# Earlier rounding of the first half of the attention result on the scalar engine, and a loop-variable rename in the two FFN matmul helpers

A Trainium2 kernel in raw Bass, reviewed for correctness before it was run.

## The reference

~~~python
import numpy as np
import jax
import jax.numpy as jnp
def _softmax(x, axis=-1):
    return jax.nn.softmax(x, axis=axis)
def _gelu(x):
    return jax.nn.gelu(x, approximate=True)
def _silu(x):
    return jax.nn.silu(x)
def _sigmoid(x):
    return jax.nn.sigmoid(x)
def _layernorm(x, axis=-1, eps=1e-05):
    m = jnp.mean(x, axis=axis, keepdims=True)
    v = jnp.var(x, axis=axis, keepdims=True)
    return (x - m) / jnp.sqrt(v + eps)
def _scatter_add(tgt, idx, src, axis=0):
    return tgt.at[idx].add(src)
def _segment_sum(src, seg, n):
    return jax.ops.segment_sum(src, seg, n)
kernel_name = 'mk_xattn_ffn_d1_seqx_r4_5a5a89'
def setup_inputs(seed: int=0):
    np.random.seed(seed)
    _w = jnp.asarray
    def _rec_inputs():
        import jax
        import jax.numpy as jnp
        _rk = jax.random.key(seed)
        x = -0.0002928 + 1 * jax.random.normal(jax.random.fold_in(_rk, 1), (4, 512, 256), jnp.float32)
        _lenS = 512 - jax.random.randint(jax.random.fold_in(_rk, 7), (4,), 0, max(1, 512 // 4) + 1, jnp.int32)
        _lenS2 = 512 - jax.random.randint(jax.random.fold_in(_rk, 8), (4,), 0, max(1, 512 // 4) + 1, jnp.int32)
        _ctx_1024P = jax.random.normal(jax.random.fold_in(_rk, 11), (4, 16, 256), jnp.float32)
        _ctx_1024c = jax.random.dirichlet(jax.random.fold_in(_rk, 511), 0.3 * jnp.ones((16,), jnp.float32), (4, 512))
        _ctx_1024t = jnp.einsum('bsk,bkd->bsd', _ctx_1024c, _ctx_1024P)
        _ctx_1024t = _ctx_1024t * jax.lax.rsqrt(jnp.mean(jnp.square(_ctx_1024t)) + 1e-12) * 0.953939
        ctx_1024 = -1.39393e-06 + 0.999914 * (_ctx_1024t + 0.3 * jax.random.normal(jax.random.fold_in(_rk, 611), (4, 512, 256), jnp.float32))
        return (x, ctx_1024)
    x, ctx_1024 = _rec_inputs()
    def _L0_xattn_setup():
        import jax, jax.numpy as jnp
        import numpy as np
        D_MODEL = 256
        N_HEADS = 16
        D_HEAD = D_MODEL // N_HEADS
        WINDOW = 128
        def _heads(x):
            B, S, _ = x.shape
            return x.reshape(B, S, N_HEADS, D_HEAD).transpose(0, 2, 1, 3)
        key = jax.random.key(seed)
        ks = jax.random.split(key, 11)
        B, S = (1, 1024)
        s = 1.0 / np.sqrt(D_MODEL)
        return {'query': jax.random.normal(ks[0], (B, S, D_MODEL), jnp.float32), 'key': jax.random.normal(ks[1], (B, S, D_MODEL), jnp.float32), 'value': jax.random.normal(ks[2], (B, S, D_MODEL), jnp.float32), 'Wq': jax.random.normal(ks[3], (D_MODEL, D_MODEL), jnp.float32) * s, 'bq': jnp.zeros((D_MODEL,), jnp.float32), 'Wk': jax.random.normal(ks[4], (D_MODEL, D_MODEL), jnp.float32) * s, 'bk': jnp.zeros((D_MODEL,), jnp.float32), 'Wv': jax.random.normal(ks[5], (D_MODEL, D_MODEL), jnp.float32) * s, 'bv': jnp.zeros((D_MODEL,), jnp.float32), 'Wo': jax.random.normal(ks[6], (D_MODEL, D_MODEL), jnp.float32) * s, 'bo': jnp.zeros((D_MODEL,), jnp.float32)}
    _L0_xattn_all = _L0_xattn_setup()
    _L0_xattn_in = {k: v for k, v in _L0_xattn_all.items() if k in ('Wq', 'bq', 'Wk', 'bk', 'Wv', 'bv', 'Wo', 'bo')}
    del _L0_xattn_all
    def _L0_ffn_setup():
        import jax, jax.numpy as jnp
        import numpy as np
        def _binarize(w):
            alpha = jax.lax.stop_gradient(jnp.mean(jnp.abs(w), axis=1, keepdims=True))
            bw = alpha * jnp.sign(w)
            return w + jax.lax.stop_gradient(bw - w)
        key = jax.random.key(seed)
        k1, k2, k3, k4, k5 = jax.random.split(key, 5)
        D, H = (256, 1024)
        x = jax.random.normal(k1, (64, 196, D), dtype=jnp.float32)
        w1 = jax.random.normal(k2, (H, D), dtype=jnp.float32) * 0.02
        b1 = jax.random.normal(k3, (H,), dtype=jnp.float32) * 0.02
        w2 = jax.random.normal(k4, (D, H), dtype=jnp.float32) * 0.02
        b2 = jax.random.normal(k5, (D,), dtype=jnp.float32) * 0.02
        return {'x': x, 'w1': w1, 'b1': b1, 'w2': w2, 'b2': b2}
    _L0_ffn_all = _L0_ffn_setup()
    _L0_ffn_in = {k: v for k, v in _L0_ffn_all.items() if k in ('w1', 'b1', 'w2', 'b2')}
    del _L0_ffn_all
    return {'x': x, 'ctx_1024': ctx_1024, 'L0_xattn_Wq': _L0_xattn_in['Wq'], 'L0_xattn_bq': _L0_xattn_in['bq'], 'L0_xattn_Wk': _L0_xattn_in['Wk'], 'L0_xattn_bk': _L0_xattn_in['bk'], 'L0_xattn_Wv': _L0_xattn_in['Wv'], 'L0_xattn_bv': _L0_xattn_in['bv'], 'L0_xattn_Wo': _L0_xattn_in['Wo'], 'L0_xattn_bo': _L0_xattn_in['bo'], 'L0_ffn_w1': _L0_ffn_in['w1'], 'L0_ffn_b1': _L0_ffn_in['b1'], 'L0_ffn_w2': _L0_ffn_in['w2'], 'L0_ffn_b2': _L0_ffn_in['b2']}
def reference(x, ctx_1024, L0_xattn_Wq, L0_xattn_bq, L0_xattn_Wk, L0_xattn_bk, L0_xattn_Wv, L0_xattn_bv, L0_xattn_Wo, L0_xattn_bo, L0_ffn_w1, L0_ffn_b1, L0_ffn_w2, L0_ffn_b2):
    import jax
    import jax.numpy as jnp
    def _L0_xattn_ref(query, key, value, Wq, bq, Wk, bk, Wv, bv, Wo, bo):
        import jax, jax.numpy as jnp
        import numpy as np
        D_MODEL = 256
        N_HEADS = 16
        D_HEAD = D_MODEL // N_HEADS
        WINDOW = 128
        def _heads(x):
            B, S, _ = x.shape
            return x.reshape(B, S, N_HEADS, D_HEAD).transpose(0, 2, 1, 3)
        B, S, _ = query.shape
        q = _heads(query @ Wq.T + bq)
        k = _heads(key @ Wk.T + bk)
        v = _heads(value @ Wv.T + bv)
        scores = jnp.einsum('bhqd,bhkd->bhqk', q, k) / np.sqrt(D_HEAD).astype(np.float32)
        idx = jnp.arange(S)
        local = jnp.abs(idx[:, None] - idx[None, :]) <= WINDOW // 2
        scores = jnp.where(local[None, None, :, :], scores, -jnp.inf)
        attn = jax.nn.softmax(scores, axis=-1)
        ctx = jnp.einsum('bhqk,bhkd->bhqd', attn, v)
        ctx = ctx.transpose(0, 2, 1, 3).reshape(B, S, D_MODEL)
        return ctx @ Wo.T + bo
    def _L0_ffn_ref(x, w1, b1, w2, b2):
        import jax, jax.numpy as jnp
        import numpy as np
        def _binarize(w):
            alpha = jax.lax.stop_gradient(jnp.mean(jnp.abs(w), axis=1, keepdims=True))
            bw = alpha * jnp.sign(w)
            return w + jax.lax.stop_gradient(bw - w)
        bw1 = _binarize(w1)
        h = jnp.einsum('bsd,hd->bsh', x, bw1) + b1
        h = jax.nn.gelu(h, approximate=False)
        bw2 = _binarize(w2)
        out = jnp.einsum('bsh,dh->bsd', h, bw2) + b2
        return out
    x = x + _L0_xattn_ref(_layernorm(x, axis=-1), ctx_1024, ctx_1024, L0_xattn_Wq, L0_xattn_bq, L0_xattn_Wk, L0_xattn_bk, L0_xattn_Wv, L0_xattn_bv, L0_xattn_Wo, L0_xattn_bo)
    x = x + _L0_ffn_ref(_layernorm(x, axis=-1), L0_ffn_w1, L0_ffn_b1, L0_ffn_w2, L0_ffn_b2)
    return x
_drawn_inputs = setup_inputs
def setup_inputs(seed=0):
    import zlib
    import numpy as np
    out = dict(_drawn_inputs(seed))
    spreads = {'L0_xattn_bq': (0.0, 0.377),
     'L0_xattn_bk': (0.0, 0.8),
     'L0_xattn_bv': (0.0, 0.1),
     'L0_xattn_bo': (0.0, 0.1)}
    factors = {'L0_ffn_b1': 8.0, 'L0_ffn_b2': 3.376}
    for name, (base, spread) in spreads.items():
        noise = np.random.default_rng([zlib.crc32(name.encode()), seed]).standard_normal(out[name].shape)
        drawn = base * np.exp(spread * noise) if base else spread * noise
        out[name] = jnp.asarray(drawn.astype(out[name].dtype))
    for name, factor in factors.items():
        out[name] = (out[name] * factor).astype(out[name].dtype)
    return out
~~~

## The kernel before

This version passed the check below.

Parts that the change does not touch are left out, as marked.

~~~python
from contextlib import ExitStack
import concourse.bass as bass
from concourse import mybir
ALU = mybir.AluOpType
ACT = mybir.ActivationFunctionType
AX = mybir.AxisListType
F32 = mybir.dt.float32
F32R = mybir.dt.float32r
BF16 = mybir.dt.bfloat16
P = 128
B, S, D = 4, 512, 256
H, DH = 16, 16
F = 1024
REACH = 64
EPS = 1e-5
BIG = 3.0e38
C = D // P
TT = S // P
FC = F // P
QB = 32
NB = S // QB
WB = 2 * REACH // QB + 1
WIN = WB * QB
UNITS = 4
HU = H // UNITS
PER_BANK = 3
NWIN = UNITS * NB
STEPS = -(-NWIN // PER_BANK)
AHEAD = 3
RING = 6
TPAD = REACH // QB
TJ = NB + 2 * TPAD
SCALE = DH ** -0.5
C_IDENT, C_QUAD, C_HEAD, C_DELTA, C_EDGE = 0, 128, 256, 264, 296
C_END = C_EDGE + 2 * QB
# ... lines 36 to 38 left out
def runs_of(t):
    out = []
    for u, j, slot in windows_of(t):
        if out and out[-1][0] == u:
            out[-1][2] += 1
        else:
            out.append([u, j, 1, slot])
    return out
def finished_blocks(t):
    out = []
    for u, j, n, _ in runs_of(t):
        before = max(0, j - TPAD)
        after = NB if j + n == NB else max(0, j + n - TPAD)
        if after > before:
            out.append((u, before, after))
# ... lines 54 to 63 left out
HALF = S // 2
def bank_uses(prefetch, attention=True, weights=False):
    next_scores = [(("scores of next", t), t) for t in range(AHEAD)]
    if not attention:
        return Banks([(("k", 0), 3), (("k", 1), 4), (("v", 0), 5), (("v", 1), 0), (("norm1_t", 0), 1),
                      (("norm1_t", 1), 2), (("q", 0), 3), (("q", 1), 4), ("bias_out", 7)] + next_scores)
    names = []
    for t in range(AHEAD, STEPS):
        names.append((("scores", t), t % RING))
        for u in range(UNITS):
# ... lines 74 to 82 left out
    names += [(("norm2_t", n), (3, 4)[n % C]) for n in range(C)]
    names += [(("norm2_t", C + n), ((3, 4) if prefetch else (0, 1))[n]) for n in range(C)]
    names += [(("hidden", n), (5, 3, 4)[n % 3]) for n in range(FC if prefetch else 2 * FC)]
    return Banks(names + [(("ffn_out", i), 6 + i) for i in range(2)])
def hidden_pieces(last):
    if last:
        return [(n, n % FC, slice(HALF * (n // FC), HALF * (n // FC + 1))) for n in range(2 * FC)]
    return [(n, n, slice(0, S)) for n in range(FC)]
SECOND_AT = 2
DVE_OWN = 60
def xattn_ffn_kernel(nc, x, ctx_t, wq_t, wk_t, wv_t, wo_t, w1_t, w2_t, cols, rows, consts, out):
    START, FIRST = bank_uses(True, attention=False), bank_uses(True, weights=True)
    LOOP, LAST = bank_uses(True), bank_uses(False)
    with ExitStack() as ctx:
        def sb(name, shape, dt=F32):
            return ctx.enter_context(nc.sbuf_tensor(name, shape, dt))
        def sem(name):
            return ctx.enter_context(nc.semaphore(name))
        bank = [ctx.enter_context(nc.psum_tensor(f"bank{i}", [P, 512], F32)) for i in range(8)]
# ... lines 102 to 106 left out
        w1 = raw[:, 0:C * F].rearrange("p (c n) -> p c n", c=C)
        w2 = raw[:, C * F:].rearrange("p (c n) -> p c n", c=FC)
        hid = raw[:, 0:3 * S].rearrange("p (i s) -> p i s", i=3)
        x1_b2 = raw[:, 3 * S:5 * S].rearrange("p (t d) -> p t d", t=TT)
        y = raw[:, 5 * S:7 * S].rearrange("p (t d) -> p t d", t=TT)
        w_hi = sb("w_hi", [P, 4, C, D], F32R)
        w_lo = sb("w_lo", [P, 4, C, D], F32R)
        sign1 = sb("sign1", [P, C, F], F32R)
        sign2 = sb("sign2", [P, FC, D], F32R)
        alpha1 = sb("alpha1", [P, FC])
        alpha2 = sb("alpha2", [P, D])
        col = sb("col", [P, 3 * C + FC])
        bo_row = sb("bo_row", [P, D])
        b2_row = sb("b2_row", [P, D])
# ... lines 121 to 157 left out
        norm2 = sb("norm2", [P, TT, D])
        n2_hi = sb("n2_hi", [P, C, S], F32R)
        n2_lo = sb("n2_lo", [P, C, S], F32R)
        hid_hi = sb("hid_hi", [P, 3, S], F32R)
        hid_lo = sb("hid_lo", [P, 3, S], F32R)
        norm1_hi, norm1_lo = n2_hi, n2_lo
        ctx_hi, ctx_lo = hid_hi[:, 0:C, :], hid_lo[:, 0:C, :]
        const_loaded = sem("const_loaded")
        x_loaded = sem("x_loaded")
# ... lines 167 to 190 left out
        n2_hi_ready = sem("n2_hi_ready")
        hid_hi_ready, hid_lo_ready = sem("hid_hi_ready"), sem("hid_lo_ready")
        y_ready = sem("y_ready")
        def part(tile_ap, offset, *dims):
            return bass.AP(tile_ap.tensor, tile_ap.offset + offset, [tile_ap.ap[0], *dims])
        def uses_before(plan, b, name):
            if name[0] == "scores" and name[1] < AHEAD:
                name = ("scores of next", name[1])
                if plan is FIRST:
                    plan = START
                else:
                    plan, b, name = of_last_row(plan, b, name)
            i, n = plan.place[name]
# ... lines 204 to 219 left out
        class Own:
            def __init__(self, eng, done):
                self.eng, self.done, self.base, self.n = eng, done, 0, 0
            def mark(self, ins):
                self.n += 1
                return ins.then_inc(self.done, 1)
            def wait(self):
                self.eng.wait_ge(self.done, self.base + self.n)
# ... lines 228 to 264 left out
        def _(pool):
# ... lines 266 to 274 left out
            def k_diag_odd(plan, b, m):
                wait_read(pool, plan, b, ("k", m))
                for p in range(HU):
# ... lines 278 to 280 left out
                    if p == 0:
                        i = pool.tensor_tensor(dst, keys, part(mask, 0, [0, NB], [0, QB]), ALU.mult)
                    else:
                        i = pool.tensor_scalar(dst, keys, mask, 1.0, ALU.mult, ALU.mult)
                i.then_inc(k_diag_pool, 1)
# ... lines 286 to 300 left out
            def iteration(plan, b):
# ... lines 302 to 304 left out
                if plan is FIRST:
                    fold_sizes(w1, C, 2)
                    fold_sizes(w2, FC, 4)
                for m in range(C):
                    for half in range(2):
# ... lines 310 to 337 left out
                own.enter((b - 1) * 3 + before)
                iteration(LOOP, b)
                assert own.n == 3
            own.enter((B - 2) * 3 + before)
            iteration(LAST, B - 1)
        @block.scalar
        def _(act):
            def copy_norm1_t(plan, b, c):
                i = wait_filled(act, plan, b, ("norm1_t", c))
                act.activation(norm1_t[:, c, :], bank[i][:, :], ACT.Identity).then_inc(emptied[i], 1)
            def upper_norm1(plan, b, c):
                i = wait_filled(act, plan, b, ("norm1_t", c))
                act.activation(norm1_hi[:, c, :], bank[i][:, :], ACT.Identity).then_inc(norm1_hi_ready, 1)
            def upper_ctx(plan, b, c):
                if c == 0:
                    act.wait_ge(ctx_loaded, 16 * b + 32)
                    if plan is not FIRST:
                        for i in range(2):
                            wait_filled(act, *of_last_row(plan, b, ("ffn_out", i)))
                act.activation(ctx_hi[:, c, :], ctx_in[:, c, :], ACT.Identity).then_inc(ctx_hi_ready, 1)
            def project_bias(plan, b, kind, m):
                dst, bias = {"q": (q_dst, bq), "k": (k_dst, bk)}[kind]
                i = wait_filled(act, plan, b, (kind, m))
                act.activation(dst[m], bank[i][:, :], ACT.Identity, bias=bias[:, m:m + 1]).then_inc(emptied[i], 1)
            q_dst = [q_t[:, m, REACH:REACH + S] for m in range(C)]
            k_dst = [k_t[:, m, :] for m in range(C)]
            def exp_step(plan, b, t):
                act.wait_ge(shifted, b * STEPS + (t + 1))
                i, _ = uses_before(plan, b, ("scores", t))
                w = WIN * len(windows_of(t))
                act.activation(probs[:, t % 3, :, :].rearrange("p a b -> p (a b)")[:, 0:w],
                               bank[i][:, 0:w], ACT.Exp, scale=SCALE).then_inc(emptied[i], 1)
            def num_den(plan, b, u, half):
                m, r = u // 2, 64 * (u % 2)
                q = slice(HALF * half, HALF * (half + 1))
                i = wait_filled(act, plan, b, ("context", u))
                if u == 2:
                    act.wait_ge(ctx_raw_ready, 2 * C * b + (half + 1))
                act.activation(num[r:r + 64, m, q], bank[i][r:r + 64, q], ACT.Identity)
                act.activation(den[r:r + 64, q], bank[i][64 - r:128 - r, q],
                               ACT.Identity).then_inc(emptied[i] if half else half_read, 1)
            def upper_attn(b, m, half):
                act.wait_ge(ctx_raw_ready, 2 * C * b + (2 * m + half + 1))
                q = slice(HALF * half, HALF * (half + 1))
                act.activation(attn_hi[:, m, q], num[:, m, q], ACT.Identity).then_inc(attn_hi_ready, 1)
            def upper_norm2(plan, b, half):
                q = slice(HALF * half, HALF * (half + 1))
                for c in range(C):
                    i = wait_filled(act, plan, b, ("norm2_t", C * half + c))
                    act.activation(n2_hi[:, c, q], bank[i][:, 0:HALF], ACT.Identity).then_inc(n2_hi_ready, 1)
            def sign_or_size(n, size):
                if n == 0:
                    act.wait_ge(w12_loaded, 32)
                w = raw[:, C * F // 2 * n:C * F // 2 * (n + 1)]
                sign = (sign1, sign2)[n // 2][:, :, :].rearrange("p a b -> p (a b)")
                if size:
                    act.wait_ge(signs_ready, n + 1)
                    act.activation(w, w, ACT.Abs).then_inc(abs_ready, 1)
                else:
                    act.activation(sign[:, C * F // 2 * (n % 2):C * F // 2 * (n % 2 + 1)], w,
                                   ACT.Sign).then_inc(signs_ready, 1)
            def iteration(plan, b):
                prefetch = plan is not LAST
                for t in range(STEPS + 2):
                    if prefetch and t + AHEAD in T1_AT:
                        upper_norm1(plan, b, T1_AT.index(t + AHEAD))
                    if prefetch and t == STEPS - 4:
                        project_bias(plan, b, "k", 0)
                    if t < STEPS:
                        exp_step(plan, b, t)
                    for u in range(UNITS):
                        if t == last_step(u) + 2:
                            num_den(plan, b, u, 0)
                            num_den(plan, b, u, 1)
                    if plan is FIRST and 3 <= t < 7:
                        i = t - 3
                        if i == 3:
                            act.wait_ge(wo_loaded, 16)
                        act.activation(w_hi[:, i, :, :], (wq, wk, wv, wo)[i][:, :, :],
                                       ACT.Identity).then_inc(w_hi_ready, 1)
                    if t == STEPS:
                        for half in range(2):
                            upper_attn(b, 0, half)
                    if prefetch and t in (9, 10):
                        upper_ctx(plan, b, t - 9)
                    if plan is FIRST and 8 <= t < 16:
                        sign_or_size((t - 8) // 2, t % 2 == 1)
                    if plan is not FIRST and t == 6:
                        act.wait_ge(y_ready, b)
                        act.dma_start(tokens(out, (b - 1) * (S * D)), y[:, :, :]).then_inc(y_free, 16)
                if prefetch:
                    project_bias(plan, b, "q", 0)
                upper_attn(b, 1, 0)
                if prefetch:
                    project_bias(plan, b, "q", 1)
                    project_bias(plan, b, "k", 1)
                upper_attn(b, 1, 1)
                act.activation(wait_slot[:, 1:2], ones[:, 0:1], ACT.Gelu)
                upper_norm2(plan, b, 0)
                if prefetch:
                    upper_norm2(plan, b, 1)
                if plan is FIRST:
                    wait_read(act, plan, b, "alpha1")
                for n, i, q in hidden_pieces(plan is LAST):
                    if plan is LAST and n == SECOND_AT:
                        upper_norm2(plan, b, 1)
                    k, w = wait_filled(act, plan, b, ("hidden", n)), q.stop - q.start
                    act.activation(hid[:, n % 3, 0:w], bank[k][:, 0:w], ACT.Gelu, bias=b1[:, i:i + 1],
                                   scale=alpha1[:, i:i + 1]).then_inc(emptied[k], 1)
                    wait_read(act, plan, b, ("hidden", n))
                    act.activation(hid_hi[:, n % 3, 0:w], hid[:, n % 3, 0:w],
                                   ACT.Identity).then_inc(hid_hi_ready, 1)
            act.dma_start(wk[:, :, :], wk_t.rearrange("(c p) n -> p c n", p=P)).then_inc(wk_loaded, 16)
            act.dma_start(const[:, :], consts).then_inc(const_loaded, 16)
            act.dma_start(col[:, :], cols).then_inc(const_loaded, 16)
            act.wait_ge(ones_ready, 1)
            act.activation(wait_slot[:, 1:2], ones[:, 0:1], ACT.Exp)
            act.wait_ge(const_loaded, 32)
            for m in range(C):
                project_bias(START, 0, "k", m)
            for c in range(C):
                copy_norm1_t(START, 0, c)
            act.wait_ge(tables_ready, 1)
            for m in range(C):
                project_bias(START, 0, "q", m)
            act.sem_inc(y_free, 16)
            iteration(FIRST, 0)
            with act.Fori(1, B - 1) as b:
                iteration(LOOP, b)
            iteration(LAST, B - 1)
        @block.vector
        def _(dve):
            own = Own(dve, dve_done)
            def statistics(src, stats, mv, stats_ready, tiles):
                for t in tiles:
                    own.mark(dve.bn_stats(stats[:, t, :], src[:, t, :]))
                own.wait()
                dve.memset(wait_slot[:, 0:1], 0.0)
                for t in tiles:
                    i = dve.bn_aggr(mv[:, t, :], stats[:, t, :])
                i.then_inc(stats_ready, 1)
            def normalize(src, mv, rstd, dst, rstd_ready, made, ready, tiles):
                dve.wait_ge(rstd_ready, made)
                for t in tiles:
                    i = dve.tensor_scalar(dst[:, t, :], src[:, t, :], mv[:, t, 0:1], rstd[:, t:t + 1],
                                          ALU.subtract, ALU.mult)
                i.then_inc(ready, 1)
            def k_diag_even(plan, b, m, heads):
                wait_read(dve, plan, b, ("k", m))
                for p in heads:
                    i = dve.tensor_scalar(
                        k_diag[:, 2 * m, :, QB * p:QB * (p + 1)],
                        k_t[:, m, :].rearrange("r (j k) -> r j k", k=QB),
                        head_mask[:, 2 * p:2 * p + 1], None, ALU.mult)
                if HU - 1 in heads:
                    i.then_inc(k_diag_dve, 1)
            def v_transpose(plan, b, m):
                i = wait_filled(dve, plan, b, ("v", m))
                dve.transpose(v_t[:, m, :], bank[i][:, :]).then_inc(emptied[i], 1)
            def v_ones_set(m):
                dve.wait_ge(zeros_ready, m + 1)
                for u in (2 * m, 2 * m + 1):
                    dve.tensor_copy(part(v_ones[:, u, 0, 64 * (1 - u % 2):], 0, [P, NB], [DH, HU], [1, DH]),
# ... lines 501 to 511 left out
            def step_max(plan, b, t, rows_on=0):
                i = wait_filled(dve, plan, b, (("scores", "scores of next")[rows_on], t))
                for u, j, n, slot in runs_of(t):
                    own.mark(dve.tensor_reduce(
                        part_max[:, u % 2, j + TPAD:j + TPAD + n, :].rearrange("p a b -> p (a b)"),
                        bank[i][:, WIN * slot:WIN * (slot + n)].rearrange("p (a b) -> p a b", b=QB),
                        AX.X, ALU.max, apply_transpose=True))
                own.wait()
                for u, i0, i1 in finished_blocks(t):
                    first = part_max[:, u % 2, i0, WB - 1:WB]
                    own.mark(dve.tensor_reduce(
                        neg_max[:, u % 2, i0:i1],
                        part(first, 0, [WB, i1 - i0], [WB - 1, WB]),
                        AX.X, ALU.max, negate=True))
                own.wait()
                for u, i0, i1 in finished_blocks(t):
# ... lines 528 to 539 left out
            def wait_num_den(plan, b, m, half):
                if half:
                    wait_read(dve, plan, b, ("context", 2 * m))
                    wait_read(dve, plan, b, ("context", 2 * m + 1))
                else:
                    dve.wait_ge(half_read, UNITS * b + (2 * m + 2))
            def mean_size(plan, name, dst, count):
                i = wait_filled(dve, plan, 0, name)
                dve.tensor_scalar(dst[:, :], bank[i][:, 0:dst.shape[1]], 1.0 / count, None,
                                  ALU.mult).then_inc(emptied[i], 1)
            def residual(plan, b, i):
                k = wait_filled(dve, plan, b, ("attn_out", i))
                dve.tensor_tensor(x1[:, i, :], bank[k][:, 0:D], x_bo[:, i, :], ALU.add).then_inc(emptied[k], 1)
            def statistics2(plan, b, half):
                tiles = range(TT // 2 * half, TT // 2 * (half + 1))
# ... lines 555 to 557 left out
            def lower_norm2(plan, b, half):
                q = slice(HALF * half, HALF * (half + 1))
                for c in range(C):
                    n = C * half + c
                    i, _ = uses_before(plan, b, ("norm2_t", n))
                    dve.wait_ge(n2_hi_ready, 2 * C * b + (n + 1))
                    dve.tensor_tensor(n2_lo[:, c, q], bank[i][:, 0:HALF], n2_hi[:, c, q].bitcast(F32),
                                      ALU.subtract).then_inc(emptied[i], 1)
            def scale_out(plan, b, i):
                k = wait_filled(dve, *of_last_row(plan, b, ("ffn_out", i)))
                dve.tensor_tensor(norm2[:, 2 * i:2 * i + 2, :], bank[k][:, :].rearrange("p (t d) -> p t d", d=D),
                                  part(alpha2[:, :], 0, [0, 2], [1, D]), ALU.mult).then_inc(emptied[k], 1)
            def finish_row(plan, b):
# ... lines 571 to 581 left out
            def iteration(plan, b):
                prefetch = plan is not LAST
                recip_at = (last_step(1) + AHEAD + 3, last_step(1) + AHEAD + 5)
                if plan is not FIRST:
                    for i in range(2):
                        scale_out(plan, b, i)
                for t in range(AHEAD, STEPS):
                    step_max(plan, b, t)
                    if plan is not FIRST and t == 4:
                        finish_row(plan, b)
                    if prefetch and t == (8 if plan is FIRST else 5):
                        dve.wait_ge(x_loaded, 16 * b + 32)
                        statistics(x_in, stats1, mv1, stats1_ready, range(TT))
                    if prefetch and t == (10 if plan is FIRST else 7):
                        normalize(x_in, mv1, rstd1, norm1, rstd1_ready, b + 2, norm1_ready, range(TT))
                    if prefetch and t in T1_AT:
                        c = T1_AT.index(t)
                        i, _ = uses_before(plan, b, ("norm1_t", c))
                        dve.wait_ge(norm1_hi_ready, C * b + (c + 1))
                        dve.tensor_tensor(norm1_lo[:, c, :], bank[i][:, :], norm1_hi[:, c, :].bitcast(F32),
                                          ALU.subtract).then_inc(emptied[i], 1)
                    if prefetch and t in (14, 15):
# ... lines 604 to 654 left out
                for n, _, q in hidden_pieces(plan is LAST):
                    if prefetch:
                        heads = range(0, 2) if n in (3, 6) else range(2, HU)
                        if n < AHEAD:
                            step_max(plan, b, n, 1)
                        elif n < 5:
                            v_place(plan, b, 0, heads)
                        elif n == 5:
                            k_diag_even(plan, b, 1, range(HU))
                        else:
                            v_place(plan, b, 1, heads)
                    if plan is LAST and n == SECOND_AT:
                        lower_norm2(plan, b, 1)
                    if plan is LAST and n == FC + 3:
                        scale_out(LAST, B, 0)
                    if plan is LAST and n == FC + 4:
                        finish_half(0)
                    w = q.stop - q.start
                    dve.wait_ge(hid_hi_ready, b * FC + (n + 1))
                    dve.tensor_tensor(hid_lo[:, n % 3, 0:w], hid[:, n % 3, 0:w],
                                      hid_hi[:, n % 3, 0:w].bitcast(F32),
                                      ALU.subtract).then_inc(hid_lo_ready, 1)
                if plan is LAST:
                    scale_out(LAST, B, 1)
# ... lines 679 to 703 left out
            dve.wait_ge(rows_loaded, 32)
            dve.tensor_tensor(bo_row[:, :], bank[i][:, 0:D], bo_row[:, :], ALU.add).then_inc(emptied[i], 1)
            iteration(FIRST, 0)
            before = own.n
# ... lines 708 to 714 left out
        def _(pe):
# ... lines 716 to 720 left out
            def keep_busy(n):
                for _ in range(n):
                    pe.matmul(bank[2][:, 0:P], ones[:, :], ones[:, :], start=True, stop=True)
            def transpose_norm(plan, b, name, src, c, tiles):
                i = take(plan, b, name)
                for k, t in enumerate(tiles):
                    ins = pe.transpose(bank[i][:, P * k:P * (k + 1)], src[:, t, P * c:P * (c + 1)], ident)
                ins.then_inc(filled[i], 1)
            def transpose_norm2(plan, b, half):
                pe.wait_ge(norm2_ready, 2 * b + (half + 1))
# ... lines 731 to 733 left out
            def project(plan, b, kind, m):
                i = take(plan, b, (kind, m))
                half = slice(P * m, P * (m + 1))
                if plan is START:
                    w, src = {"q": (wq, norm1_t), "k": (wk, ctx_in), "v": (wv, ctx_in)}[kind]
                    passes = [(w[:, c, half], src[:, c, :]) for c in range(C)]
                else:
                    n = ("q", "k", "v").index(kind)
                    hi, lo = (norm1_hi, norm1_lo) if kind == "q" else (ctx_hi, ctx_lo)
                    passes = [(w[:, n, c, half], src[:, c, :]) for c in range(C)
                              for w, src in ((w_hi, hi), (w_lo, hi), (w_hi, lo))]
                for k, (w, src) in enumerate(passes):
                    ins = pe.matmul(bank[i][:, :], w, src, start=(k == 0), stop=(k == len(passes) - 1))
                ins.then_inc(filled[i], 1)
            def scores(plan, b, t, rows_on=0):
                i = take(plan, b, (("scores", "scores of next")[rows_on], t))
                b = b + rows_on
                n = len(windows_of(t))
                pe.matmul(part(bank[i][:, 0:1], 0, [WIN, n], [WIN - QB, 2], [1, QB]), ident16[:, :],
                          part(edge16[:, 0, 0:1], 0, [0, n], [QB, 2], [1, QB]),
                          start=True, stop=False, skip_group_check=True)
                for u, j, slot in windows_of(t):
                    if j == 0 and u % 2 == 0:
                        pe.wait_ge(k_diag_dve, C * b + (u // 2 + 1))
                    if j == 0 and u % 2 == 1:
                        pe.wait_ge(k_diag_pool, C * b + (u // 2 + 1))
                    w0 = 1 if j < TPAD else 0
                    w1_ = WB - 1 if j >= NB - TPAD else WB
                    ins = pe.matmul(bank[i][:, WIN * slot + QB * w0:WIN * slot + QB * w1_],
                                    k_diag[:, u, j, :], q_t[:, u // 2, QB * (j + w0):QB * (j + w1_)],
                                    start=False, stop=False, skip_group_check=True)
                ins.then_inc(filled[i], 1)
            def shift(plan, b, t):
                i, _ = uses_before(plan, b, ("scores", t))
                u, j, _ = windows_of(t)[-1]
                last = NB * u + min(j + 2 * TPAD, NB - 1)
                pe.wait_ge(max_ready, b * STEPS + (last // PER_BANK + 1))
                for u, j, n, slot in runs_of(t):
                    ins = pe.matmul(bank[i][:, WIN * slot:WIN * (slot + n)], quad_ones[:, :],
                                    part(max_diag[:, u % 2, QB * j:QB * j + 1], 0, [QB, n], [1, WIN]),
                                    start=False, stop=True, skip_group_check=True)
                ins.then_inc(shifted, 1)
            def context(plan, b, t):
                wait_read(pe, plan, b, ("scores", t))
                for u, j, slot in windows_of(t):
                    if j == 0:
                        take(plan, b, ("context", u))
                        pe.wait_ge(v_ready, C * b + (u // 2 + 1))
                    i, _ = uses_before(plan, b, ("context", u))
                    i0, i1 = max(0, j - TPAD), min(NB, j + TPAD + 1)
                    w0 = i0 - j + TPAD
                    ins = pe.matmul(bank[i][:, QB * i0:QB * i1], v_ones[:, u, j, :],
                                    probs[:, t % 3, slot, QB * w0:QB * (w0 + i1 - i0)],
                                    start=(j == 0), stop=(j == NB - 1), skip_group_check=True)
                    if j == NB - 1:
                        ins.then_inc(filled[i], 1)
            def attention_out(plan, b, i):
                k = take(plan, b, ("attn_out", i))
                done = 2 * C * b + (2 * C - 1 + i // (TT // 2))
                for m in range(C):
                    for attn, w in ((attn_hi, w_hi), (attn_hi, w_lo), (attn_lo, w_hi)):
                        if m == C - 1:
                            pe.wait_ge(attn_hi_ready if attn is attn_hi else attn_ready, done)
                        ins = pe.matmul(bank[k][:, 0:D], attn[:, m, P * i:P * (i + 1)], w[:, 3, m, :],
                                        start=(m == 0 and attn is attn_hi and w is w_hi),
                                        stop=(m == C - 1 and attn is attn_lo))
                ins.then_inc(filled[k], 1)
            def sums_of_sizes(plan, which):
                k = take(plan, 0, which)
                if which == "alpha1":
                    pe.wait_ge(folded, 1)
                    for i in range(FC):
                        ins = pe.matmul(bank[k][:, i:i + 1], w1[:, 0, P * i:P * (i + 1)], ones[:, 0:1],
                                        start=True, stop=True)
                else:
                    pe.wait_ge(folded, 2)
                    ins = pe.matmul(bank[k][:, 0:D], ones[:, :], w2[:, 0, :], start=True, stop=True)
                ins.then_inc(filled[k], 1)
            def hidden(plan, b, n, i, q):
                k, w = take(plan, b, ("hidden", n)), q.stop - q.start
                for half_ in (n2_hi, n2_lo):
                    for c in range(C):
                        if i == 0:
                            m = C * (q.stop // HALF - 1) + c
                            if half_ is n2_hi:
                                pe.wait_ge(n2_hi_ready, 2 * C * b + (m + 1))
                            else:
                                wait_read(pe, plan, b, ("norm2_t", m))
                        ins = pe.matmul(bank[k][:, 0:w], sign1[:, c, P * i:P * (i + 1)], half_[:, c, q],
                                        start=(c == 0 and half_ is n2_hi),
                                        stop=(c == C - 1 and half_ is n2_lo))
                ins.then_inc(filled[k], 1)
            def ffn_out(plan, b, n, i, q):
                for half_ in (hid_hi, hid_lo):
                    pe.wait_ge(hid_hi_ready if half_ is hid_hi else hid_lo_ready, b * FC + (n + 1))
                    for t in range(q.start // P, q.stop // P):
                        k, _ = uses_before(plan, b, ("ffn_out", t // 2))
                        if i == 0 and t % 2 == 0 and half_ is hid_hi:
                            take(plan, b, ("ffn_out", t // 2))
                        ins = pe.matmul(bank[k][:, D * (t % 2):D * (t % 2 + 1)],
                                        half_[:, n % 3, P * t - q.start:P * (t + 1) - q.start],
                                        sign2[:, i, :], start=(i == 0 and t % 2 == 0 and half_ is hid_hi),
                                        stop=(i == FC - 1 and half_ is hid_lo), skip_group_check=True)
                        if i == FC - 1 and t % 2 and half_ is hid_lo:
                            ins.then_inc(filled[k], 1)
            def iteration(plan, b):
                prefetch = plan is not LAST
                for t in range(AHEAD, STEPS):
                    scores(plan, b, t)
                    if prefetch and t in T1_AT:
                        if t == T1_AT[0]:
                            pe.wait_ge(norm1_ready, b + 2)
                        transpose_norm(plan, b, ("norm1_t", T1_AT.index(t)), norm1, T1_AT.index(t), range(TT))
                    if prefetch and t == STEPS - 1:
                        if plan is FIRST:
                            pe.wait_ge(w_lo_ready, 4)
                        pe.wait_ge(ctx_lo_ready, C * b + C)
                        project(plan, b, "k", 0)
                    if t > AHEAD:
                        context(plan, b, t - AHEAD - 1)
                    shift(plan, b, t - AHEAD)
                shift(plan, b, STEPS - 3)
                shift(plan, b, STEPS - 2)
                context(plan, b, STEPS - 4)
                shift(plan, b, STEPS - 1)
                for t in range(STEPS - 3, STEPS):
                    context(plan, b, t)
                if prefetch:
                    for c in range(C):
                        wait_read(pe, plan, b, ("norm1_t", c))
                    for m in range(C):
                        project(plan, b, "q", m)
                    project(plan, b, "k", 1)
                else:
                    keep_busy(14)
                if plan is FIRST:
                    sums_of_sizes(plan, "alpha1")
                pe.wait_ge(attn_ready, 2 * C * b + 2 * (C - 1))
                attention_out(plan, b, 0)
                attention_out(plan, b, 1)
                if prefetch:
                    project(plan, b, "v", 0)
                attention_out(plan, b, 2)
                attention_out(plan, b, 3)
                if prefetch:
                    project(plan, b, "v", 1)
                    scores(plan, b, 0, 1)
                else:
                    keep_busy(5)
                if plan is FIRST:
                    sums_of_sizes(plan, "alpha2")
                transpose_norm2(plan, b, 0)
                if prefetch:
                    for t in range(1, AHEAD):
                        scores(plan, b, t, 1)
                    transpose_norm2(plan, b, 1)
                pieces = hidden_pieces(plan is LAST)
                for k in range(len(pieces) + 2):
                    if plan is LAST and k == SECOND_AT:
                        transpose_norm2(plan, b, 1)
                    if k < len(pieces):
                        hidden(plan, b, *pieces[k])
                    if k >= 2:
                        ffn_out(plan, b, *pieces[k - 2])
            pe.wait_ge(ones_ready, 1)
            keep_busy(9)
            pe.wait_ge(ctx_loaded, 16)
            pe.wait_ge(wk_loaded, 16)
            for m in range(C):
                project(START, 0, "k", m)
            pe.wait_ge(wv_loaded, 16)
            project(START, 0, "v", 0)
            pe.wait_ge(const_loaded, 32)
            pe.wait_ge(norm1_ready, 1)
            for c in range(C):
                transpose_norm(START, 0, ("norm1_t", c), norm1, c, range(TT))
            project(START, 0, "v", 1)
            for c in range(C):
                wait_read(pe, START, 0, ("norm1_t", c))
            pe.wait_ge(wq_loaded, 16)
            for m in range(C):
                project(START, 0, "q", m)
            wait_read(pe, START, 0, ("q", 0))
            pe.wait_ge(tables_ready, 1)
# ... lines 918 to 922 left out
            for m in range(C):
                ins = pe.matmul(bank[i][:, 0:D], ones[:, :], norm2[:, m, :], start=(m == 0), stop=(m == C - 1))
            ins.then_inc(filled[i], 1)
            iteration(FIRST, 0)
            with pe.Fori(1, B - 1) as b:
                iteration(LOOP, b)
            iteration(LAST, B - 1)
def kernel(x, ctx_1024, L0_xattn_Wq, L0_xattn_bq, L0_xattn_Wk, L0_xattn_bk, L0_xattn_Wv, L0_xattn_bv,
# ... lines 931 to 960 left out
    args = [nc.dram_tensor(name, a.shape, mybir.dt.from_np(a.dtype), kind="ExternalInput").ap()
            for name, a in arrays.items()]
    out = nc.dram_tensor("y_out", (B, S, D), F32, kind="ExternalOutput").ap()
# ... lines 964 to 967 left out
~~~

## The change

The attention result is split into a float32r upper part and a residual, and both parts feed the output projection. For units 0 and 1 the upper part was made on the scalar engine after the last exponential step. It now runs in steps 17 and 18, one sequence half per step, so that this work leaves the tail between attention and the output projection. In `hidden` and `ffn_out` the variable over the upper and lower operands is renamed from `half_` to `side`, with the same matmuls and flags.

~~~diff
--- before.py
+++ after.py
@@ -414,11 +414,10 @@
                         if i == 3:
                             act.wait_ge(wo_loaded, 16)
                         act.activation(w_hi[:, i, :, :], (wq, wk, wv, wo)[i][:, :, :],
                                        ACT.Identity).then_inc(w_hi_ready, 1)
-                    if t == STEPS:
-                        for half in range(2):
-                            upper_attn(b, 0, half)
+                    if t in (17, 18):
+                        upper_attn(b, 0, t - 17)
                     if prefetch and t in (9, 10):
                         upper_ctx(plan, b, t - 9)
                     if plan is FIRST and 8 <= t < 16:
                         sign_or_size((t - 8) // 2, t % 2 == 1)
@@ -810,32 +809,32 @@
                     ins = pe.matmul(bank[k][:, 0:D], ones[:, :], w2[:, 0, :], start=True, stop=True)
                 ins.then_inc(filled[k], 1)
             def hidden(plan, b, n, i, q):
                 k, w = take(plan, b, ("hidden", n)), q.stop - q.start
-                for half_ in (n2_hi, n2_lo):
+                for side in (n2_hi, n2_lo):
                     for c in range(C):
                         if i == 0:
                             m = C * (q.stop // HALF - 1) + c
-                            if half_ is n2_hi:
+                            if side is n2_hi:
                                 pe.wait_ge(n2_hi_ready, 2 * C * b + (m + 1))
                             else:
                                 wait_read(pe, plan, b, ("norm2_t", m))
-                        ins = pe.matmul(bank[k][:, 0:w], sign1[:, c, P * i:P * (i + 1)], half_[:, c, q],
-                                        start=(c == 0 and half_ is n2_hi),
-                                        stop=(c == C - 1 and half_ is n2_lo))
+                        ins = pe.matmul(bank[k][:, 0:w], sign1[:, c, P * i:P * (i + 1)], side[:, c, q],
+                                        start=(c == 0 and side is n2_hi),
+                                        stop=(c == C - 1 and side is n2_lo))
                 ins.then_inc(filled[k], 1)
             def ffn_out(plan, b, n, i, q):
-                for half_ in (hid_hi, hid_lo):
-                    pe.wait_ge(hid_hi_ready if half_ is hid_hi else hid_lo_ready, b * FC + (n + 1))
+                for side in (hid_hi, hid_lo):
+                    pe.wait_ge(hid_hi_ready if side is hid_hi else hid_lo_ready, b * FC + (n + 1))
                     for t in range(q.start // P, q.stop // P):
                         k, _ = uses_before(plan, b, ("ffn_out", t // 2))
-                        if i == 0 and t % 2 == 0 and half_ is hid_hi:
+                        if i == 0 and t % 2 == 0 and side is hid_hi:
                             take(plan, b, ("ffn_out", t // 2))
                         ins = pe.matmul(bank[k][:, D * (t % 2):D * (t % 2 + 1)],
-                                        half_[:, n % 3, P * t - q.start:P * (t + 1) - q.start],
-                                        sign2[:, i, :], start=(i == 0 and t % 2 == 0 and half_ is hid_hi),
-                                        stop=(i == FC - 1 and half_ is hid_lo), skip_group_check=True)
-                        if i == FC - 1 and t % 2 and half_ is hid_lo:
+                                        side[:, n % 3, P * t - q.start:P * (t + 1) - q.start],
+                                        sign2[:, i, :], start=(i == 0 and t % 2 == 0 and side is hid_hi),
+                                        stop=(i == FC - 1 and side is hid_lo), skip_group_check=True)
+                        if i == FC - 1 and t % 2 and side is hid_lo:
                             ins.then_inc(filled[k], 1)
             def iteration(plan, b):
                 prefetch = plan is not LAST
                 for t in range(AHEAD, STEPS):
~~~

## The check

The check is the build for the chip, then a run in the instruction-level simulator with its race detector on. The run must end, and the outputs must be finite and agree with the reference within bounds. The ways it can end:

A. it passes
B. a data race: two accesses to the same memory (SBUF, PSUM or DRAM) that nothing orders, a PSUM bank conflict among them
C. a semaphore race: a wait that different increments can meet, or an increment or clear that is not ordered with a wait and can change what the wait sees
D. deadlock or hang: instructions wait on each other for ever, whether the build finds the cycle, the simulator stops, or the run times out
E. NaN or inf turns up in an output or on the way
F. wrong values: finite, but they differ from the reference by more than the check allows
G. a read of memory that was never written or still holds another tile's data, or an access out of bounds
H. the build refuses the kernel: no space, an operand or instruction that the hardware rules do not allow, or a check of the builder such as low-precision accumulation
I. the chip stops the program with an error

## The review, before the run

**Step numbers.** NWIN is 64 and PER_BANK is 3, so STEPS is 22 and the scalar loop runs t = 0..23 under every plan. The last window of unit u is 16u+15, so the last steps are 5, 10, 15 and 21, and `num_den` runs at t = 7, 12, 17 and 23. `if t in (17, 18)` has no plan condition. `t - 17` gives halves 0 and 1 once each.

**RAW on `num[:, 0, :]`.** `upper_attn(b, 0, half)` waits for `ctx_raw_ready` at 4b+1, then 4b+2. At t = 17, `num_den` for u = 2 runs first in the body, and it already waits for those two values because `den` is reused. The moved calls therefore add no blocking wait. Unit 2 writes `num[0:64, 1, q]`, a different column from the one being rounded.

**Deadlock.** The existing wait at t = 17 needs both reciprocals of the first pair, which start at vector steps `recip_at` = (16, 18). `exp_step(17)` needs shift 17, whose last window is 48+9 = 57. That requires `max_ready` of b·22+20, so the vector engine has finished the max of step 19 and has passed the first reciprocal. Only then does the scalar engine reach the new code. Anything waiting on `attn_hi_ready` is released earlier than before, never later.

**WAR on `attn_hi`.** Its readers in row b-1 are the PE in `attention_out` and the engine that makes the residual. The PE issues row b-1's `attention_out` before the shifts of row b, and `exp_step(17)` waits on `shifted` at b·STEPS+18. The PE also waited for row b-1's final `attn_ready` before its last `attention_out` calls, so the residual's reads are ordered too. A residual write triggered earlier inherits the same order through `attn_hi_ready`.

**WAR on `num`.** The scalar engine's next write to column 0 is row b+1's `num_den` at t = 7, after row b's `attention_out`, as before.

**Counts.** `attn_hi_ready` still rises by four per row, in the order (0,0), (0,1), (1,0), (1,1), from one engine only. For m = 1 the PE waits for 4b+3 and 4b+4. Before `attention_out` it waits for `attn_ready` at 4b+2. No wait can be met by a different increment than before.

**PSUM.** `upper_attn` touches SBUF only. No bank use, `filled` or `emptied` increment moves relative to its wait.

**Rename.** In `hidden`, the iterator, the wait choice, the moving operand, `start` and `stop` all use `side`. In `ffn_out`, so do the wait choice, the `take` condition, the stationary operand, `start`, `stop` and the closing `then_inc` condition. No `half_` remains in either function, and `side` shadows nothing shown.

**Numerics and dtypes.** The same activation reads the same `num` values and writes the same `attn_hi`. Identity adds no new function, and the Gelu preload still comes after the loop.

**Least trusted place.** The allocations of `attn_hi` and `attn_lo` are in omitted lines, and this kernel shares storage elsewhere (`norm1_hi, norm1_lo = n2_hi, n2_lo`). In the FIRST plan the PE waits for `w_lo_ready` at its t = 21, just ahead of shift 18. The old position at t = 22 came after that wait. Half 0 at t = 17 follows only shift 17, issued at PE t = 20, so it no longer does. If `attn_hi` shared bytes with a raw projection weight, that PE wait would no longer order half 0 after the residual of that weight. Nothing shown suggests such sharing: the weights feed START matmuls as plain float32, while `attn_hi` is an operand beside the float32r `w_hi`. Sharing with a START-only buffer would already be ordered.

Chances: A 88%, B 5%, C 1%, D 2%, E 0.5%, F 1.5%, G 1%, H 1%, I 0%.

Forecast: A.

## The result

The version passed the check.

## Which parts matter

Each of these was run through the same check:

- the change without its part at lines 418 to 420 (from `if t == STEPS:`) of the kernel before: passed the check

## Why

**Source ready before the moved read.** At scalar step 17 the loop body runs `exp_step`, then `num_den` for unit 2, then the new `upper_attn(b, 0, t - 17)`. The last step of unit 2 is 47 // 3 = 15, so its `num_den` falls at t = 17. Its two calls wait on `act.wait_ge(ctx_raw_ready, 2 * C * b + (half + 1))`, that is 4b+1 and 4b+2. These are the same values `upper_attn(b, 0, 0)` and `upper_attn(b, 0, 1)` need. The move therefore adds no wait that the scalar engine had not already passed. Unit 2 writes `num[r:r + 64, m, q]` with m = 1, and the moved call reads m = 0.

**Destination free.** `attn_hi` is last read in row b-1 by `attention_out` on the PE and by the maker of the residual, which is in left-out lines. The PE issues row b-1's `attention_out` before any `shift` of row b. Scalar step 17 passes `act.wait_ge(shifted, b * STEPS + (t + 1))`, which is 22b+18, in `exp_step` before it reaches the moved call. The residual is ordered too, because the PE waited on `attn_ready` up to `done` before its last low passes. Row 0 has no earlier reader in the shown code.

**Counts.** `attn_hi_ready` rises four times per row, from one engine, in an unchanged order: (0,0), (0,1), (1,0), (1,1). The m = 1 calls still come after the loop. The PE waits of 4b+3 and 4b+4 keep their meaning, and the total over four rows is 16.

**Rename.** In `hidden` and `ffn_out` every use of the old name becomes `side`: the wait choice, the operand, the `take` condition, `start`, `stop` and the closing increment. A left-over `half_` would be an undefined name in the shown code and would stop the build.

**Slips that would have broken it (reasoned from the code, not run).**
- The neighbouring line is guarded: `if prefetch and t in (9, 10)`. The same guard on the moved call would skip row 3. `attn_hi_ready` would then end at 14, and the PE's wait for 15 in `attention_out` could never be met.
- Half 1 placed at t = 12 would close a cycle, if `recip_at` places the second reciprocal at vector step 18 as its definition suggests (its use is left out). In scalar code order the wait for 4b+2 would stand at t = 12, ahead of `exp_step` 13. The reciprocal follows `step_max` 18, which needs `scores` 18. On the PE, `scores` 18 stands after `context` 13, and that waits for `exp_step` 13.

**What the runs decide.** The full change passed, and so did the version with the old `if t == STEPS:` block kept, which is the rename alone. So neither part introduces a fault the check sees, and the rename is clean by itself. The move without the rename was not run.

**Not settled.** The allocation of `attn_hi` and `attn_lo` is left out. The pass shows no conflict from the earlier write, but not whether separate storage or some other ordering is the reason. Whether the move saves time was not run.

## On a chip

The moved activation rests on completion increments attached to the producing instructions and on matmuls finishing in program order; the Trainium skill's pages "PSUM — Partial Sum Buffer" and "TensorE: Matmul & The Clock Gate" support both for the chip. The shown results do not say whether the chip rounds to float32r as the simulator does, or whether the earlier placement shortens the tail.

## The review in hindsight

The forecast was right. The deciding step was "`num_den` for u = 2 runs first in the body, and it already waits for those two values because `den` is reused": it shows that the moved calls cannot block on anything new. The write-after-read argument through `shifted` at b·STEPS+18 closed the other main risk.

The deadlock paragraph leans on `recip_at` being used inside the vector step loop, which falls in left-out lines. The conclusion does not need it, since the earlier `num_den` wait suffices. The doubt about shared storage was fairly kept open: the review worked out that half 0 at t = 17 no longer follows the `w_lo_ready` wait (half 1 at t = 18, which comes after shift 18, still does), and the pass shows no harm from it.

## What to carry to other kernels

When a call moves earlier on one engine, first look for a wait already passed at the new place that covers its source. Then find the wait that puts it after the last reader of its destination in the previous trip. Check that the order and number of its increments stay the same under every plan, including the last row, where neighbouring lines are guarded. Also list which waits on other engines used to stand before the old position and no longer stand before the new one, because shared storage may depend on them.
